# A change to a kernel

A Trainium2 kernel in raw Bass. Each change is traced through the code before it is run; then its result is given, and at the end why.

## The inputs

From the reference program:

~~~python
kernel_name = 'mk_adaln_d1_jaxref_r4_0abbfa'
_drawn_inputs = setup_inputs
def setup_inputs(seed: int=0):
    np.random.seed(seed)
    _w = jnp.asarray
    def _L0_attn_setup():
        import math
        import jax, jax.numpy as jnp
        import numpy as np
        EMB = 256
        HEADS = 16
        HEAD_DIM = EMB // HEADS
        def _srms_norm(x, eps=1e-12):
            dtype = x.dtype
            xf = x.astype(jnp.float32)
            scale = 1.0 / math.sqrt(x.shape[-1])
            n = jnp.linalg.norm(xf * scale, axis=-1, keepdims=True)
            return (xf / jnp.maximum(n, eps)).astype(dtype)
        key = jax.random.key(seed)
        ks = jax.random.split(key, 6)
        b, l = (4, 1024)
        x = jax.random.normal(ks[0], (b, l, EMB), dtype=jnp.float32)
        std = math.sqrt(2.0 / (EMB + EMB))
        Wq = jax.random.normal(ks[1], (EMB, EMB), dtype=jnp.float32) * std
        Wk = jax.random.normal(ks[2], (EMB, EMB), dtype=jnp.float32) * std
        Wv = jax.random.normal(ks[3], (EMB, EMB), dtype=jnp.float32) * std
        Wu = jax.random.normal(ks[4], (EMB, EMB), dtype=jnp.float32) * std
        Wo = jax.random.normal(ks[5], (EMB, EMB), dtype=jnp.float32) * std
        return {'x': x, 'Wq': Wq, 'Wk': Wk, 'Wv': Wv, 'Wu': Wu, 'Wo': Wo}
    _L0_attn_in = _L0_attn_setup()
    def _L0_ffn_setup():
        import jax, jax.numpy as jnp
        import numpy as np
        key = jax.random.key(seed)
        k1, k2, k3, k4 = jax.random.split(key, 4)
        B, T, M = (4, 512, 256)
        E, F = (16, 1024)
        x = jax.random.normal(k1, (B, T, M), dtype=jnp.float32) * 0.02
        Wg = jax.random.normal(k2, (M, E), dtype=jnp.float32) * 0.02
        w1 = jax.random.normal(k3, (E, M, F), dtype=jnp.float32) * 0.02
        w2 = jax.random.normal(k4, (E, F, M), dtype=jnp.float32) * 0.02
        return {'x': x, 'Wg': Wg, 'w1': w1, 'w2': w2}
    _L0_ffn_in = _L0_ffn_setup()
    _L0_c = _w((lambda *s: np.random.randn(*s).astype(np.float32) * 0.05)(4, 256))
    _L0_wmod = _w((lambda *s: np.random.randn(*s).astype(np.float32) * 0.05)(256, 6 * 256) * 256 ** (-0.5))
    _d = {'L0_attn_x': _L0_attn_in['x'], 'L0_attn_Wq': _L0_attn_in['Wq'], 'L0_attn_Wk': _L0_attn_in['Wk'], 'L0_attn_Wv': _L0_attn_in['Wv'], 'L0_attn_Wu': _L0_attn_in['Wu'], 'L0_attn_Wo': _L0_attn_in['Wo'], 'L0_ffn_Wg': _L0_ffn_in['Wg'], 'L0_ffn_w1': _L0_ffn_in['w1'], 'L0_ffn_w2': _L0_ffn_in['w2'], 'L0_c': _L0_c, 'L0_wmod': _L0_wmod}
    _x0 = _d['L0_attn_x']
    _d['L0_attn_x'] = jax.random.normal(jax.random.fold_in(jax.random.key(seed), 1), (4, 2048, 256), dtype=_x0.dtype)
    del _x0
    return _d
def setup_inputs(seed=0):
    import zlib
    import numpy as np
    out = dict(_drawn_inputs(seed))
    spreads = {}
    factors = {'L0_ffn_Wg': 8.0, 'L0_ffn_w1': 8.0, 'L0_ffn_w2': 8.0}
    for name, (base, spread) in spreads.items():
        noise = np.random.default_rng([zlib.crc32(name.encode()), seed]).standard_normal(out[name].shape)
        drawn = base * np.exp(spread * noise) if base else spread * noise
        out[name] = jnp.asarray(drawn.astype(out[name].dtype))
    for name, factor in factors.items():
        out[name] = (out[name] * factor).astype(out[name].dtype)
    return out
~~~

## The kernel

This version passes the check below. Parts that the changes do not touch are left out, as marked.

~~~python
from contextlib import ExitStack
import concourse.bass as bass
from concourse import mybir
ALU = mybir.AluOpType
ACT = mybir.ActivationFunctionType
AX = mybir.AxisListType
F32 = mybir.dt.float32
F32R = mybir.dt.float32r
BF16 = mybir.dt.bfloat16
U32 = mybir.dt.uint32
P = 128
START = 2
def n(count):
    return count + START
def adaln_block_kernel(nc, x, w_kvuq, w_o, w_gate, w_experts, c_t, w_mod, out):
    NBLK, _, XW = x.shape
    D = w_o.shape[2]
    H = D // P
    T = XW // D
    BLK = T * P
    NB = c_t.shape[2]
    PER = NBLK // NB
    E = w_gate.shape[2]
    EW = w_experts.shape[2]
    F = EW // (2 * H)
    NF = F // P
# ... lines 27 to 29 left out
    ROW = 2 * D + 8
    GATE0, TOKEN = 2 * D, 2 * D + NB
    FAR = 65536.0
    LN_EPS, RMS_FLOOR = 1e-5, 1e-12
# ... lines 34 to 39 stand in the diff
            return ctx.enter_context(nc.semaphore(name))
        bank = [ctx.enter_context(nc.psum_tensor(f"bank{i}", [P, 512], F32)) for i in range(8)]
        X = bank[0:2]
# ... lines 43 to 54 stand in the diff
        def asb(name, shape, dt=F32):
            return sb(name, shape, dt, attention)
        before = asb("before", [P, P], BF16)
# ... lines 58 to 72 left out
        c_silu = asb("c_silu", [P, H, NB])
        shift1 = asb("shift1", [P, H, NBLK])
        scale1 = asb("scale1", [P, H, NBLK])
        GA, SB, CB = range(3)
        mods = asb("mods", [P, NB, 3, D])
# ... lines 78 to 96 left out
        kv_lo = asb("kv_lo", [P, H, P], F32R)
# ... lines 98 to 109 stand in the diff
        x1 = asb("x1", [P, T, D])
# ... lines 111 to 131 left out
        picked = asb("picked", [P, T, E])
        place = asb("place", [P, T])
        over = asb("over", [P, T])
        first_slot = asb("first_slot", [P, T])
# ... lines 136 to 148 stand in the diff
        weights_in = sem("weights_in")
        x_in, xr_in = sem("x_in"), sem("xr_in")
# ... lines 151 to 165 stand in the diff
            sem(s) for s in ("att_done", "g_turned", "wo_done", "h2_turned", "logits_done", "places_done"))
        e_turned, hid_done, y_part = sem("e_turned"), sem("hid_done"), sem("y_part")
        xn_done, h_scaled, kv_hi_out, u_out, q_out, sq_out, rms_out = (
            sem(s) for s in ("xn_done", "h_scaled", "kv_hi_out", "u_out", "q_out", "sq_out", "rms_out"))
        gt_hi_out, x1_copied, h2t_out, prob_out = (
            sem(s) for s in ("gt_hi_out", "x1_copied", "h2t_out", "prob_out"))
        e_hi_out, f_hi_out, w_hi_out, factor0_out = (
            sem(s) for s in ("e_hi_out", "f_hi_out", "w_hi_out", "factor0_out"))
# ... lines 174 to 183 left out
        e_lo_done, f_lo_done, w_lo_done, factor_step, scaled_done, token_done = (
            sem(s) for s in ("e_lo_done", "f_lo_done", "w_lo_done", "factor_step", "scaled_done", "token_done"))
        stats1_seen, stats2_seen, scatter_turn = (
            sem(s) for s in ("stats1_seen", "stats2_seen", "scatter_turn"))
        rstd1_step, rstd1_done, h_lo_done, q_lo_done, rstd2_done, res_done = (
            sem(s) for s in ("rstd1_step", "rstd1_done", "h_lo_done", "q_lo_done", "rstd2_done", "res_done"))
        block = ctx.enter_context(nc.Block())
        def run_steps(eng, step, batch_end, last):
# ... lines 192 to 211 left out
        def run_experts(eng, body, last):
            body(0, 0, 0, False, True)
            body(1, 0, 1, True, True)
            with eng.Fori(1, E // 2 - 1) as pair:
                body(2 * pair, pair, 0, True, True)
                body(2 * pair + 1, pair, 1, True, True)
# ... lines 218 to 223 stand in the diff
        @block.sync
# ... lines 225 to 231 stand in the diff
                for e in range(PER):
                    sp.dma_start(slots[s * PER + e], rows[:, :, :]).then_inc(zeros_out, 16)
            def load_x(i):
                sp.wait_ge(xn_done, n(i))
                sp.dma_start(xa[:, :, :], x[i]).then_inc(x_in, 16)
            def swap_x1(j, more):
                sp.wait_ge(x1_done, n(2 * j + 2))
# ... lines 239 to 273 stand in the diff
            start_counts(pool, rstd1_step, rstd1_done, h_lo_done, q_lo_done, rstd2_done, res_done)
# ... lines 275 to 277 left out
            nc.gpsimd.memset(ident[:, :], 0.0).then_inc(tri_made, 1)
# ... lines 279 to 315 left out
            def step(i, b, r, p1, p2, p3, ahead):
# ... lines 317 to 332 left out
            def batch_end(b):
                if isinstance(b, int) and b == 0:
                    split_q(0, 0)
# ... lines 336 to 338 left out
            def scatter_rows(k):
# ... lines 340 to 344 left out
                for t in range(T):
                    nc.gpsimd.indirect_dma_start(
                        dispatched, bass.IndirectOffsetOnAxis(ap=slot_no[:, t:t + 1], axis=0),
                        rows[:, t, :], None, bounds_check=E * CAP - 1, oob_is_err=False).then_inc(rows_out, 16)
            def last(k):
                rstd_second(k)
                scatter_rows(k)
# ... lines 352 to 359 stand in the diff
                pool.wait_ge(x1_out, 16 * NBLK)
# ... lines 361 to 366 left out
            def body(e, pair, y, prev, nxt):
# ... lines 368 to 371 left out
        def _(act):
# ... lines 373 to 380 left out
            def normalise_first(i):
                act.wait_ge(rstd1_done, n(i + 1))
                act.wait_ge(h_turned, n(2 * i))
                for t in range(T):
                    ins = nc.scalar.activation(xn[:, t, :], xa[:, t, :], ACT.Identity, bias=bias1[:, t:t + 1],
                                               scale=rstd1[:, t:t + 1])
                ins.then_inc(xn_done, 1)
# ... lines 388 to 402 left out
            def kv_high(i, t):
                act.wait_ge(kv_done, n(4 * i + t + 1))
                act.wait_ge(kv_summed, n(4 * i + t - 1))
                nc.scalar.activation(k_hi[t % 2][:, :], KV[t % 2][:, 0:D], ACT.Relu)
                nc.scalar.activation(v2[t % 2][:, :, 0:P], KV[t % 2][:, D:2 * D].rearrange("p (c w) -> p c w", c=H),
                                     ACT.Copy).then_inc(kv_hi_out, 1)
# ... lines 409 to 412 left out
            def copy_x1(k):
                act.wait_ge(x1_done, n(2 * k + 2))
                act.wait_ge(rows_out, 16 * (T * k + 1))
                act.wait_ge(zeros_out, 16 * E)
                nc.scalar.activation(rows[:, :, D:2 * D], x1[:, :, :], ACT.Copy).then_inc(x1_copied, 1)
# ... lines 418 to 426 left out
            normalise_first(0)
            scale_h(0)
            def step(i, b, r, p1, p2, p3, ahead):
# ... lines 430 to 436 stand in the diff
                        act.wait_ge(ssq_sum, n(j))
# ... lines 438 to 458 stand in the diff
                    keep_q(i, j, r, 0, p2)
                if p2:
                    for c in range(H):
# ... lines 462 to 467 stand in the diff
                    silu_u(i, r, 1)
                    keep_q(i, j, r, 1, p2)
                if ahead:
# ... lines 471 to 478 left out
            def batch_end(b):
                if isinstance(b, int) and b == 0:
                    q_high(0, 0)
            def last(k):
                copy_x1(k)
# ... lines 484 to 523 stand in the diff
            start_counts(dve, stats1_done, mv1_done, var1_done, kv_lo_done, places_read,
# ... lines 525 to 531 stand in the diff
            def norm_stats_first(i):
                dve.wait_ge(x_in, 16 * (i + 1))
                for t in range(T):
                    ins = nc.vector.bn_stats(stats1[:, t, :], xa[:, t, :])
                ins.then_inc(stats1_done, 1)
                dve.wait_ge(stats1_done, n(i + 1))
                dve.sem_inc(stats1_seen, 1)
                for t in range(T):
                    ins = nc.vector.bn_aggr(mv1[:, t, :], stats1[:, t, :])
                ins.then_inc(mv1_done, 1)
                dve.wait_ge(mv1_done, n(i + 1))
# ... lines 543 to 551 stand in the diff
                                        w4_hi[:, c, :], ALU.subtract).then_inc(w4_lo_done, 1)
            dve.wait_ge(mod_t_done, 1)
            by_row = UB[:, 0:2 * H * NB].rearrange("p (a c b) -> p a c b", a=2, c=H)
            nc.vector.tensor_copy(shift1[:, :, :].rearrange("p c (b r) -> p c b r", r=PER),
                                  by_row[:, 0, :, :].unsqueeze(3).to_broadcast([P, H, NB, PER])).then_inc(mod_t_read, 1)
# ... lines 557 to 559 left out
            def kv_low(i, t):
                dve.wait_ge(kv_hi_out, n(4 * i + t + 1))
                nc.vector.scalar_tensor_tensor(out=k_lo[t % 2][:, :], in0=KV[t % 2][:, 0:D], scalar=0.0,
                                               in1=k_hi[t % 2][:, :], op0=ALU.max, op1=ALU.subtract)
                nc.vector.tensor_tensor(v2[t % 2][:, :, P:2 * P],
                                        KV[t % 2][:, D:2 * D].rearrange("p (c w) -> p c w", c=H),
                                        v2[t % 2][:, :, 0:P], ALU.subtract).then_inc(kv_lo_done, 1)
            def batch_end(b):
# ... lines 568 to 575 left out
                nc.vector.tensor_tensor(kv_a[:, :, :], kv_a[:, :, :], kv_b[:, :, :], ALU.add).then_inc(att_kv_step, 1)
                dve.wait_ge(att_kv_step, n(3 * b + 2))
                nc.vector.tensor_copy(kv_hi[:, :, :], kv_a[:, :, :]).then_inc(att_kv_step, 1)
                dve.wait_ge(att_kv_step, n(3 * b + 3))
# ... lines 580 to 586 stand in the diff
                nc.vector.tensor_copy(wog_hi[:, :, :], wog).then_inc(wog_step, 1)
                dve.wait_ge(wog_step, n(2 * b + 2))
# ... lines 589 to 615 stand in the diff
                    ins = nc.vector.bn_stats(stats2[:, t, :], x1[:, t, :])
# ... lines 617 to 689 left out
            def step(i, b, r, p1, p2, p3, ahead):
                j, k = i - PER, i - PER - 1
                if p3:
                    stats_second(k)
                if p1:
# ... lines 695 to 704 stand in the diff
                        dve.wait_ge(g_turned, n(2 * j))
                        dve.wait_ge(u_out, n(2 * j + pr + 1))
                        dve.wait_ge(sq_out, n(2 * j + pr + 1))
                        nc.vector.tensor_tensor(g[:, 2 * pr:2 * pr + 2, :].rearrange("p t d -> p (t d)"), O[pr][:, :],
                                                u_ring[:, r, 2 * pr:2 * pr + 2, :].rearrange("p t d -> p (t d)"),
                                                ALU.mult).then_inc(gated, 1)
                    nc.vector.tensor_reduce(ssq[:, :], sq[:, :, :].rearrange("p t (h w) -> p (t h) w", w=HEAD),
                                            AX.X, ALU.add).then_inc(ssq_sum, 1)
                    dve.wait_ge(ssq_sum, n(j + 1))
# ... lines 714 to 719 stand in the diff
                if p2:
# ... lines 721 to 737 left out
                if p2:
                    for pr in range(2):
# ... lines 740 to 745 left out
# ... lines 746 to 755 stand in the diff
                modulate(k)
# ... lines 757 to 773 stand in the diff
            def scale_y(e, y):
                dve.wait_ge(y_part, n(NF * (e + 1)))
                dve.wait_ge(factor_step, n((NB - 1) * (e + 1)))
                results_landed(e)
                for pr in range(2):
                    ins = nc.vector.tensor_tensor(res[y][:, 2 * pr:2 * pr + 2, :].rearrange("p t d -> p (t d)"),
                                                  Y[y][pr][:, :],
                                                  factor[:, 2 * pr:2 * pr + 2, :].rearrange("p t d -> p (t d)"), ALU.mult)
# ... lines 782 to 815 stand in the diff
            start_counts(pe, h_turned, kv_done, u_done, q_done, kv_summed, att_done, g_turned, wo_done,
                         h2_turned, logits_done, places_done, e_turned, hid_done, y_part, mod_done)
            def tile(t):
                return slice(t * P, (t + 1) * P)
            def turn(src, done):
                for c in range(H):
                    for t in range(T):
# ... lines 823 to 829 stand in the diff
                    for kk in range(H):
# ... lines 831 to 836 stand in the diff
# ... lines 837 to 842 left out
            def project_tile(i, t):
# ... lines 844 to 889 left out
            def attend(j, bj):
                pe.wait_ge(att_kv, n(bj + 1))
                pe.wait_ge(q_lo_done, n(2 * j + 2))
                for pr in range(2):
                    pe.wait_ge(x1_done, n(2 * j - 1 + pr))
                    for t in (2 * pr, 2 * pr + 1):
                        for c in range(H):
                            dst = O[pr][:, (t % 2) * D + c * P:(t % 2) * D + (c + 1) * P]
                            nc.tensor.matmul(dst, q_hi[:, c, tile(t)], kv_hi[:, c, :], start=True, stop=False)
                            nc.tensor.matmul(dst, q_hi[:, c, tile(t)], kv_lo[:, c, :], start=False, stop=False)
                            ins = nc.tensor.matmul(dst, q_lo[:, c, tile(t)], kv_hi[:, c, :], start=False, stop=True)
                    ins.then_inc(att_done, 1)
# ... lines 902 to 930 left out
            def count_places(k):
# ... lines 932 to 943 left out
                ins.then_inc(places_done, 1)
            def step(i, b, r, p1, p2, p3, ahead):
# ... lines 946 to 958 stand in the diff
                    turn_h2(k, i if p1 else None)
                if p1:
# ... lines 961 to 973 left out
                if ahead:
                    turn_xn(i + 1, j if p2 else None)
                if p3:
# ... lines 977 to 1044 stand in the diff
    import concourse.bacc as bacc
    from concourse.bass_utils import run_bass_kernel_spmd
    def halves(w):
# ... lines 1048 to 1053 left out
    w1 = np.asarray(L0_ffn_w1).reshape(experts, -1, P, hidden).transpose(0, 2, 1, 3).reshape(experts, P, -1)
    w2 = np.asarray(L0_ffn_w2).reshape(experts, -1, P, d).transpose(0, 2, 1, 3).reshape(experts, P, -1)
# ... lines 1056 to 1071 left out
~~~

## The check

Each version is built for the chip and then run in the instruction-level simulator with its race detector on. The run must end, and the outputs must be finite and agree with the reference within bounds. A version can fail by a data race, a semaphore race, a deadlock, NaN or inf, wrong values, a read of memory that it has not written, or a refusal by the build. The simulator fills memory that was never written with NaN and refuses most reads of bytes that still belong to an earlier tile.

## Change 1, to the kernel above

~~~diff
--- before.py
+++ after.py
@@ -34,6 +34,9 @@
     assert CAP == BLK and H == 2 and T == 4 and PER == 4 and D % HEAD == 0
     dispatched = nc.dram_tensor("dispatched_dram", [E * CAP, ROW], F32, kind="Internal").ap()
     slots = dispatched.rearrange("(e p t) w -> e p (t w)", p=P, t=T)
+    mod_dram = nc.dram_tensor("mod_rows_dram", [NB, 4, D], F32, kind="Internal").ap()
+    slots_rows = dispatched.rearrange("(e p t) w -> e p t w", p=P, t=T)
+    slots_h, slots_x1 = slots_rows[:, :, :, 0:D], slots_rows[:, :, :, D:ROW]
     out_blocks = out.rearrange("(i p t) d -> i p (t d)", p=P, t=T)
     with ExitStack() as ctx:
         def sem(name):
@@ -43,12 +46,13 @@
         KV = bank[2:4]
         UB, KVSUM = bank[4], bank[5]
         O = bank[6:8]
+        HID = KV + X[0:1]
         Y = [[UB, KVSUM], O]
         def sb(name, shape, dt=F32, stack=ctx):
             return stack.enter_context(nc.sbuf_tensor(name, shape, dt))
         ident = sb("ident", [P, P])
         gb_all = sb("gb_all", [P, NB, D])
-        w_raw = sb("w_raw", [P, EW])
+        w_raw = [sb("w_raw0", [P, EW]), None]
         w_hi = [sb("w_hi0", [P, EW], F32R), None]
         w_lo = [sb("w_lo0", [P, EW], F32R), None]
         attention = ExitStack()
@@ -98,12 +102,12 @@
         q_hi = asb("q_hi", [P, H, BLK], F32R)
         q_lo = asb("q_lo", [P, H, BLK], F32R)
         sq = asb("sq", [P, T, D])
-        c_wide = sq[:, :, :].rearrange("p t d -> p (t d)").rearrange("p (h b w) -> p h b w", h=H, b=NB)
         ssq = asb("ssq", [P, T * NH])
         rms = asb("rms", [P, T * NH])
         rrms = asb("rrms", [P, T * NH])
         g = asb("g", [P, T, D])
-        g_size, g_sign = g[:, 0, :], g[:, 1, :]
+        mod_rows = g[0:NB, :, :]
+        g_size, g_sign = sq[0:NB, 0, :], sq[0:NB, 1, :]
         gt_hi = asb("gt_hi", [P, H, BLK], F32R)
         gt_lo = asb("gt_lo", [P, H, BLK], F32R)
         xr = asb("xr", [P, T, D])
@@ -136,13 +140,16 @@
         slot = asb("slot", [P, T])
         slot_no = asb("slot_no", [P, T], U32)
         attention.close()
+        w_raw[1] = sb("w_raw1", [P, EW])
         w_hi[1] = sb("w_hi1", [P, EW], F32R)
         w_lo[1] = sb("w_lo1", [P, EW], F32R)
-        got = [sb(f"got{i}", [P, T, ROW]) for i in range(2)]
+        got_h = [sb(f"got_h{i}", [P, T, D]) for i in range(2)]
+        got_x1 = [sb(f"got_x1{i}", [P, T, ROW - D]) for i in range(2)]
+        GATE1, TOKEN1 = GATE0 - D, TOKEN - D
         e_hi = [sb(f"e_hi{i}", [P, H, BLK], F32R) for i in range(2)]
         e_lo = [sb(f"e_lo{i}", [P, H, BLK], F32R) for i in range(2)]
-        f_hi = [sb(f"f_hi{i}", [P, BLK], F32R) for i in range(2)]
-        f_lo = [sb(f"f_lo{i}", [P, BLK], F32R) for i in range(2)]
+        f_hi = [sb(f"f_hi{i}", [P, BLK], F32R) for i in range(3)]
+        f_lo = [sb(f"f_lo{i}", [P, BLK], F32R) for i in range(3)]
         factor = sb("factor", [P, T, D])
         res = [sb(f"res{i}", [P, T, D]) for i in range(2)]
         token_at = [sb(f"token_at{i}", [P, T], U32) for i in range(2)]
@@ -151,15 +158,16 @@
         zeros_out = sem("zeros_out")
         x1_out = sem("x1_out")
         rows_out = sem("rows_out")
-        w_in = sem("w_in")
-        got_in = [sem("got_in0"), sem("got_in1")]
+        w_in = [sem("w_in0"), sem("w_in1")]
+        h_in = [sem("h_in0"), sem("h_in1")]
+        x1_in = [sem("x1_in0"), sem("x1_in1")]
         res_out = sem("res_out")
         rows_zero, consts_pool, consts_dve = sem("rows_zero"), sem("consts_pool"), sem("consts_dve")
         tri_made = sem("tri_made")
         c_ready, mod_t_done, mod_t_read, w4_hi_done, w4_lo_done = (
             sem(s) for s in ("c_ready", "mod_t_done", "mod_t_read", "w4_hi_done", "w4_lo_done"))
-        c_spread, mod_done, mod_read, g_guard = (
-            sem(s) for s in ("c_spread", "mod_done", "mod_read", "g_guard"))
+        mod_done, g_guard, mod_rows_out, mods_in = (
+            sem(s) for s in ("mod_done", "g_guard", "mod_rows_out", "mods_in"))
         h_turned, kv_done, u_done, q_done, kv_summed = (
             sem(s) for s in ("h_turned", "kv_done", "u_done", "q_done", "kv_summed"))
         att_done, g_turned, wo_done, h2_turned, logits_done, places_done = (
@@ -218,6 +226,8 @@
             body(E - 2, E // 2 - 1, 0, True, True)
             body(E - 1, E // 2 - 1, 1, True, False)
             last(E - 1, E // 2 - 1, 1)
+        def chunk_freed(e, f):
+            return NF * e + (f - 2 if f >= 3 else (-1, 0, 0)[f])
         def start_counts(eng, *sems):
             for s in sems:
                 eng.sem_inc(s, START)
@@ -225,7 +235,7 @@
         def _(sp):
             sp.dma_start(xa[:, :, :], x[0]).then_inc(x_in, 16)
             sp.dma_start(q_ring[:, 0:2, :, :], w_kvuq).then_inc(weights_in, 16)
-            sp.dma_start(w_raw[:, 0:H * 6 * D], w_mod).then_inc(weights_in, 16)
+            sp.dma_start(w_raw[0][:, 0:H * 6 * D], w_mod).then_inc(weights_in, 16)
             sp.dma_start(wo[:, :, :], w_o).then_inc(weights_in, 16)
             sp.wait_ge(rows_zero, 1)
             def zero_slots(s):
@@ -239,35 +249,57 @@
                 sp.dma_start(out_blocks[j], x1[:, :, :]).then_inc(x1_out, 16)
                 if more:
                     sp.dma_start(xr[:, :, :], x[j + 1]).then_inc(xr_in, 16)
+            load_x(1)
+            sp.wait_ge(g_guard, 6)
+            sp.dma_start(mod_dram, mod_rows).then_inc(mod_rows_out, 16)
+            sp.wait_ge(mod_rows_out, 16)
+            sp.dma_start(mods[:, :, :, :], mod_dram[:, 0:3, :].unsqueeze(0).to_broadcast([P, NB, 3, D])).then_inc(mods_in, 16)
+            sp.dma_start(gb_all[:, :, :], mod_dram[:, 3, :].unsqueeze(0).to_broadcast([P, NB, D])).then_inc(mods_in, 16)
             with sp.Fori(0, PER) as s:
-                load_x(s + 1)
+                load_x(s + 2)
                 zero_slots(s)
             sp.dma_start(xr[:, :, :], x[0]).then_inc(xr_in, 16)
-            with sp.Fori(PER, NBLK - 1) as s:
-                load_x(s + 1)
+            sp.wait_ge(mod_done, 2)
+            sp.dma_start(w_raw[0][:, :], w_experts[0]).then_inc(w_in[0], 16)
+            with sp.Fori(PER, NBLK - 2) as s:
+                load_x(s + 2)
                 swap_x1(s - PER, True)
-            sp.wait_ge(mod_done, n(2 * NB))
-            sp.dma_start(w_raw[:, :], w_experts[0]).then_inc(w_in, 16)
-            with sp.Fori(NBLK - 1 - PER, NBLK - 1) as j:
+            with sp.Fori(NBLK - 2 - PER, NBLK - 1) as j:
                 swap_x1(j, True)
             swap_x1(NBLK - 1, False)
             sp.wait_ge(x1_out, 16 * NBLK)
             sp.wait_ge(rows_out, 16 * (NBLK * T + 1))
-            sp.dma_start(got[0][:, :, :], slots[0]).then_inc(got_in[0], 16)
-            sp.dma_start(got[1][:, :, :], slots[1]).then_inc(got_in[1], 16)
-            def load_w(e):
-                sp.wait_ge(w_hi_out, n(4 * e))
-                sp.wait_ge(w_lo_done, n(4 * e))
-                sp.dma_start(w_raw[:, :], w_experts[e]).then_inc(w_in, 16)
-            def load_rows(e, y):
-                sp.wait_ge(res_done, n(e - 1))
-                sp.dma_start(got[y][:, :, :], slots[e]).then_inc(got_in[y], 16)
-            load_w(1)
-            with sp.Fori(1, E // 2) as pair:
-                load_w(2 * pair)
-                load_rows(2 * pair, 0)
-                load_w(2 * pair + 1)
-                load_rows(2 * pair + 1, 1)
+            def load_h(e, y):
+                if not (isinstance(e, int) and e < 2):
+                    sp.wait_ge(e_turned, n(2 * (e - 1)))
+                sp.dma_start(got_h[y][:, :, :], slots_h[e]).then_inc(h_in[y], 16)
+            def load_x1(e, y):
+                if not (isinstance(e, int) and e < 2):
+                    sp.wait_ge(res_done, n(e - 1))
+                sp.dma_start(got_x1[y][:, :, :], slots_x1[e]).then_inc(x1_in[y], 16)
+            def load_w(e, y):
+                if not (isinstance(e, int) and e < 2):
+                    sp.wait_ge(w_hi_out, n(4 * (e - 1)))
+                    sp.wait_ge(w_lo_done, n(4 * (e - 1)))
+                sp.dma_start(w_raw[y][:, :], w_experts[e]).then_inc(w_in[y], 16)
+            load_h(0, 0)
+            load_w(1, 1)
+            load_h(1, 1)
+            load_x1(0, 0)
+            load_x1(1, 1)
+            load_h(2, 0)
+            load_w(2, 0)
+            with sp.Fori(1, E // 2 - 1) as pair:
+                load_x1(2 * pair, 0)
+                load_h(2 * pair + 1, 1)
+                load_w(2 * pair + 1, 1)
+                load_x1(2 * pair + 1, 1)
+                load_h(2 * pair + 2, 0)
+                load_w(2 * pair + 2, 0)
+            load_x1(E - 2, 0)
+            load_h(E - 1, 1)
+            load_w(E - 1, 1)
+            load_x1(E - 1, 1)
             sp.wait_ge(res_out, 16 * (E * T + 1))
         @block.gpsimd
         def _(pool):
@@ -352,8 +384,8 @@
             run_steps(pool, step, batch_end, last)
             def finish(e, pair, y):
                 pool.wait_ge(scaled_done, n(e + 1))
-                pool.wait_ge(got_in[y], 16 * (pair + 1))
-                nc.gpsimd.tensor_tensor(res[y][:, :, :], res[y][:, :, :], got[y][:, :, D:2 * D],
+                pool.wait_ge(x1_in[y], 16 * (pair + 1))
+                nc.gpsimd.tensor_tensor(res[y][:, :, :], res[y][:, :, :], got_x1[y][:, :, 0:D],
                                         ALU.add).then_inc(res_done, 1)
                 pool.wait_ge(token_done, n(e + 1))
                 pool.wait_ge(res_done, n(e + 1))
@@ -430,7 +462,6 @@
                 j, k = i - PER, i - PER - 1
                 if p1:
                     kv_high(i, 0)
-                    kv_high(i, 1)
                 if p2:
                     for pr in range(2):
                         act.wait_ge(att_done, n(2 * j + pr + 1))
@@ -438,21 +469,21 @@
                         nc.scalar.activation(sq[:, 2 * pr:2 * pr + 2, :].rearrange("p t d -> p (t d)"),
                                              O[pr][:, :], ACT.Square).then_inc(sq_out, 1)
                 if p1:
+                    kv_high(i, 1)
                     if p2:
                         act.wait_ge(gated, n(2 * j + 2))
                     silu_u(i, r, 0)
-                    kv_high(i, 2)
-                if p3:
-                    copy_x1(k)
                 if p2:
                     act.wait_ge(ssq_done, n(j + 1))
                     nc.scalar.activation(rms[:, :], ssq[:, :], ACT.Sqrt, scale=1.0 / HEAD).then_inc(rms_out, 1)
                 if p1:
+                    kv_high(i, 2)
+                if p3:
+                    copy_x1(k)
+                if p1:
                     kv_high(i, 3)
                 if p2 and has_next(j):
                     q_high(j + 1, (r + 1) % PER)
-                if ahead:
-                    normalise_first(i + 1)
                 if p3:
                     keep_h2t(k)
                 if p1:
@@ -462,6 +493,8 @@
                         act.wait_ge(g_turned, n(2 * j + c + 1))
                         act.wait_ge(wo_done, n(2 * j))
                         nc.scalar.activation(gt_hi[:, c, :], X[c][:, :], ACT.Copy).then_inc(gt_hi_out, 1)
+                if ahead:
+                    normalise_first(i + 1)
                 if p3:
                     exp_logits(k)
                 if p1:
@@ -484,40 +517,40 @@
                 keep_h2t(k)
                 exp_logits(k)
             run_steps(act, step, batch_end, last)
-            def split_w(e, y, piece):
-                act.wait_ge(w_in, 16 * (e + 1))
-                act.wait_ge(y_part, n(NF * (e - 1)))
+            def split_w(e, pair, y, piece):
+                act.wait_ge(w_in[y], 16 * (pair + 1))
+                act.wait_ge(hid_done if piece < 2 else y_part, n(NF * (e - 1)))
                 part = slice(piece * EW // 4, (piece + 1) * EW // 4)
-                nc.scalar.activation(w_hi[y][:, part], w_raw[:, part], ACT.Copy).then_inc(w_hi_out, 1)
-            def rows_high(e, y):
-                for c in range(H):
-                    act.wait_ge(e_turned, n(2 * e + c + 1))
-                    act.wait_ge(hid_done, n(NF * (e - 1)))
-                    nc.scalar.activation(e_hi[y][:, c, :], X[c][:, :], ACT.Copy).then_inc(e_hi_out, 1)
-            act.wait_ge(w_in, 16)
+                nc.scalar.activation(w_hi[y][:, part], w_raw[y][:, part], ACT.Copy).then_inc(w_hi_out, 1)
+            def rows_high(e, y, c):
+                act.wait_ge(e_turned, n(2 * e + c + 1))
+                act.wait_ge(hid_done, n(NF * (e - 1)))
+                nc.scalar.activation(e_hi[y][:, c, :], X[1][:, :], ACT.Copy).then_inc(e_hi_out, 1)
+            act.wait_ge(mods_in, 32)
+            act.wait_ge(w_in[0], 16)
             for piece in range(4):
                 part = slice(piece * EW // 4, (piece + 1) * EW // 4)
-                nc.scalar.activation(w_hi[0][:, part], w_raw[:, part], ACT.Copy).then_inc(w_hi_out, 1)
-            act.wait_ge(e_turned, n(1))
-            nc.scalar.activation(e_hi[0][:, 0, :], X[0][:, :], ACT.Copy).then_inc(e_hi_out, 1)
-            act.wait_ge(e_turned, n(2))
-            nc.scalar.activation(e_hi[0][:, 1, :], X[1][:, :], ACT.Copy).then_inc(e_hi_out, 1)
+                nc.scalar.activation(w_hi[0][:, part], w_raw[0][:, part], ACT.Copy).then_inc(w_hi_out, 1)
+            for c in range(H):
+                act.wait_ge(e_turned, n(c + 1))
+                nc.scalar.activation(e_hi[0][:, c, :], X[1][:, :], ACT.Copy).then_inc(e_hi_out, 1)
             def body(e, pair, y, prev, nxt):
+                next_pair = pair + 1 if y else pair
                 for f in range(NF):
                     act.wait_ge(hid_done, n(NF * e + f + 1))
-                    act.wait_ge(y_part, n(NF * e + f - 1))
-                    nc.scalar.activation(f_hi[f % 2][:, :], KV[f % 2][:, :], ACT.Relu).then_inc(f_hi_out, 1)
-                    if nxt and f % 2 == 1:
-                        split_w(e + 1, 1 - y, f // 2)
-                    if f == 2:
+                    act.wait_ge(y_part, n(chunk_freed(e, f)))
+                    nc.scalar.activation(f_hi[f % 3][:, :], HID[f % 3][:, :], ACT.Relu).then_inc(f_hi_out, 1)
+                    if nxt and f < 4:
+                        split_w(e + 1, next_pair, 1 - y, f)
+                    if f == 3:
                         act.wait_ge(scaled_done, n(e))
-                        act.wait_ge(got_in[y], 16 * (pair + 1))
+                        act.wait_ge(x1_in[y], 16 * (pair + 1))
                         for t in range(T):
                             ins = nc.scalar.activation(factor[:, t, :], gb_all[:, 0, :], ACT.Copy,
-                                                       scale=got[y][:, t, GATE0:GATE0 + 1])
+                                                       scale=got_x1[y][:, t, GATE1:GATE1 + 1])
                         ins.then_inc(factor0_out, 1)
-                    if nxt and f == NF - 1:
-                        rows_high(e + 1, 1 - y)
+                    if nxt and f in (5, 7):
+                        rows_high(e + 1, 1 - y, (f - 5) // 2)
             run_experts(act, body, lambda e, pair, y: None)
         @block.vector
         def _(dve):
@@ -525,7 +558,7 @@
                          att_kv, att_kv_step, wog_step, wog_done, gated, ssq_sum, ssq_done, rrms_done, g_done,
                          gt_lo_done, x1_done, stats2_done, mv2_done, var2_done, xc_done, h2_done,
                          route_step, shifted_done, chosen_done, slot_step, slots_done,
-                         e_lo_done, f_lo_done, w_lo_done, factor_step, scaled_done, token_done, mod_read)
+                         e_lo_done, f_lo_done, w_lo_done, factor_step, scaled_done, token_done)
             nc.vector.memset(exponent[:, :], -0.5).then_inc(consts_dve, 1)
             nc.vector.memset(ones[:, :], 1.0).then_inc(consts_dve, 1)
             nc.vector.memset(seen[:, :], 0.0).then_inc(consts_dve, 1)
@@ -543,9 +576,6 @@
                 nc.vector.tensor_scalar(neg_mean1[:, :], mv1[:, :, 0], -1.0, None, ALU.mult)
                 nc.vector.tensor_scalar(var1[:, :], mv1[:, :, 1], LN_EPS, None, ALU.add).then_inc(var1_done, 1)
             norm_stats_first(0)
-            dve.wait_ge(c_ready, 1)
-            nc.vector.tensor_copy(c_wide,
-                                  c_silu[:, :, :].unsqueeze(3).to_broadcast([P, H, NB, P])).then_inc(c_spread, 1)
             for c in range(H):
                 dve.wait_ge(w4_hi_done, c + 1)
                 nc.vector.tensor_tensor(w4_lo[:, c, :], q_ring[:, c, :, :].rearrange("p h w -> p (h w)"),
@@ -580,7 +610,7 @@
                 nc.vector.tensor_tensor(kv_lo[:, :, :], kv_a[:, :, :], kv_hi[:, :, :],
                                         ALU.subtract).then_inc(att_kv, 1)
                 dve.wait_ge(wo_done, n(2 * PER * b))
-                dve.wait_ge(g_guard, 6 * NB)
+                dve.wait_ge(mods_in, 32)
                 ga = mods[:, b, GA, :].unsqueeze(1).to_broadcast([P, H, D])
                 nc.vector.tensor_tensor(wog, wo[:, :, :], ga, ALU.mult).then_inc(wog_step, 1)
                 dve.wait_ge(wog_step, n(2 * b + 1))
@@ -589,27 +619,21 @@
                 nc.vector.tensor_tensor(wog_lo[:, :, :], wog, wog_hi[:, :, :],
                                         ALU.subtract).then_inc(wog_done, 1)
             def make_mods():
-                guards = 0
-                for b in range(NB):
-                    for half in range(2):
-                        dve.wait_ge(mod_done, n(2 * b + half + 1))
-                        g_psum, s_psum = (O[half][:, 0:D], O[half][:, D:2 * D]) if half == 0 else (
-                            O[half][:, D:2 * D], O[half][:, 0:D])
-                        g_out = gb_all[:, b, :] if half else mods[:, b, GA, :]
-                        if guards:
-                            dve.wait_ge(g_guard, guards)
-                        nc.vector.tensor_scalar(g_size, g_psum, 0.25, None, ALU.max)
-                        nc.vector.tensor_scalar(g_sign, g_psum, 0.0, 2.0, ALU.is_ge,
-                                                ALU.mult).then_inc(g_guard, 1)
-                        nc.vector.tensor_scalar(mods[:, b, CB if half else SB, :], s_psum,
-                                                1.0 if half else 0.0, None, ALU.add).then_inc(mod_read, 1)
-                        dve.wait_ge(g_guard, guards + 1)
-                        nc.vector.scalar_tensor_tensor(out=g_size, in0=g_psum, scalar=-1.0, in1=g_size,
-                                                       op0=ALU.mult, op1=ALU.max).then_inc(g_guard, 1)
-                        dve.wait_ge(g_guard, guards + 2)
-                        nc.vector.scalar_tensor_tensor(out=g_out, in0=g_sign, scalar=-1.0, in1=g_size,
-                                                       op0=ALU.add, op1=ALU.mult).then_inc(g_guard, 1)
-                        guards += 3
+                for half in range(2):
+                    dve.wait_ge(mod_done, half + 1)
+                    halves = O[half][0:NB, 0:D], O[half][0:NB, D:2 * D]
+                    g_psum, s_psum = halves[half], halves[1 - half]
+                    nc.vector.tensor_scalar(g_size, g_psum, 0.25, None, ALU.max)
+                    nc.vector.tensor_scalar(g_sign, g_psum, 0.0, 2.0, ALU.is_ge, ALU.mult).then_inc(g_guard, 1)
+                    nc.vector.tensor_scalar(mod_rows[:, 1 + half, :], s_psum, 1.0 if half else 0.0, None, ALU.add)
+                    dve.wait_ge(g_guard, 3 * half + 1)
+                    nc.vector.scalar_tensor_tensor(out=g_size, in0=g_psum, scalar=-1.0, in1=g_size,
+                                                   op0=ALU.mult, op1=ALU.max).then_inc(g_guard, 1)
+                    dve.wait_ge(g_guard, 3 * half + 2)
+                    nc.vector.scalar_tensor_tensor(out=mod_rows[:, 3 * half, :], in0=g_sign, scalar=-1.0, in1=g_size,
+                                                   op0=ALU.add, op1=ALU.mult).then_inc(g_guard, 1)
+                    dve.wait_ge(g_guard, 3 * half + 3)
+            make_mods()
             def stats_second(k):
                 dve.wait_ge(x1_done, n(2 * k + 2))
                 for t in range(T):
@@ -695,10 +719,6 @@
                     kv_low(i, 0)
                 if p3:
                     centre(k)
-                if p1:
-                    kv_low(i, 1)
-                if ahead:
-                    norm_stats_first(i + 1)
                 if p2:
                     for pr in range(2):
                         dve.wait_ge(att_done, n(2 * j + pr + 1))
@@ -714,6 +734,10 @@
                     nc.vector.tensor_scalar(ssq[:, :], ssq[:, :], HEAD * RMS_FLOOR ** 2, None,
                                             ALU.max).then_inc(ssq_done, 1)
                 if p1:
+                    kv_low(i, 1)
+                if ahead:
+                    norm_stats_first(i + 1)
+                if p1:
                     kv_low(i, 2)
                 if p3:
                     modulate(k)
@@ -746,10 +770,6 @@
                         nc.vector.tensor_tensor(x1[:, 2 * pr:2 * pr + 2, :].rearrange("p t d -> p (t d)"), O[pr][:, :],
                                                 xr[:, 2 * pr:2 * pr + 2, :].rearrange("p t d -> p (t d)"),
                                                 ALU.add).then_inc(x1_done, 1)
-            def batch_end_all(b):
-                if isinstance(b, int) and b == 0:
-                    make_mods()
-                batch_end(b)
             def last(k):
                 stats_second(k)
                 centre(k)
@@ -757,17 +777,16 @@
                 shift_logits(k)
                 choose(k)
                 number_slots(k)
-            run_steps(dve, step, batch_end_all, last)
+            run_steps(dve, step, batch_end, last)
             def split_w(e, y, piece):
                 dve.wait_ge(w_hi_out, n(4 * e + piece + 1))
                 part = slice(piece * EW // 4, (piece + 1) * EW // 4)
-                nc.vector.tensor_tensor(w_lo[y][:, part], w_raw[:, part], w_hi[y][:, part],
+                nc.vector.tensor_tensor(w_lo[y][:, part], w_raw[y][:, part], w_hi[y][:, part],
                                         ALU.subtract).then_inc(w_lo_done, 1)
-            def rows_low(e, y):
-                for c in range(H):
-                    dve.wait_ge(e_hi_out, n(2 * e + c + 1))
-                    nc.vector.tensor_tensor(e_lo[y][:, c, :], X[c][:, :], e_hi[y][:, c, :],
-                                            ALU.subtract).then_inc(e_lo_done, 1)
+            def rows_low(e, y, c):
+                dve.wait_ge(e_hi_out, n(2 * e + c + 1))
+                nc.vector.tensor_tensor(e_lo[y][:, c, :], X[1][:, :], e_hi[y][:, c, :],
+                                        ALU.subtract).then_inc(e_lo_done, 1)
             def results_landed(e):
                 if not (isinstance(e, int) and e < 2):
                     dve.wait_ge(res_out, 16 * (T * (e - 1) + 1))
@@ -782,34 +801,35 @@
                 ins.then_inc(scaled_done, 1)
             for piece in range(4):
                 split_w(0, 0, piece)
-            rows_low(0, 0)
+            for c in range(H):
+                rows_low(0, 0, c)
             def body(e, pair, y, prev, nxt):
                 for f in range(NF):
                     dve.wait_ge(f_hi_out, n(NF * e + f + 1))
-                    nc.vector.scalar_tensor_tensor(out=f_lo[f % 2][:, :], in0=KV[f % 2][:, :], scalar=0.0,
-                                                   in1=f_hi[f % 2][:, :], op0=ALU.max,
+                    nc.vector.scalar_tensor_tensor(out=f_lo[f % 3][:, :], in0=HID[f % 3][:, :], scalar=0.0,
+                                                   in1=f_hi[f % 3][:, :], op0=ALU.max,
                                                    op1=ALU.subtract).then_inc(f_lo_done, 1)
-                    if nxt and f % 2 == 1:
-                        split_w(e + 1, 1 - y, f // 2)
-                    if prev and f == 0:
+                    if nxt and f < 4:
+                        split_w(e + 1, 1 - y, f)
+                    if prev and f == 2:
                         scale_y(e - 1, 1 - y)
-                    if f == 2:
-                        dve.wait_ge(got_in[y], 16 * (pair + 1))
+                    if f == 3:
+                        dve.wait_ge(x1_in[y], 16 * (pair + 1))
                         results_landed(e)
-                        nc.vector.tensor_scalar(token_at[y][:, :], got[y][:, :, TOKEN], FAR, None,
+                        nc.vector.tensor_scalar(token_at[y][:, :], got_x1[y][:, :, TOKEN1], FAR, None,
                                                 ALU.add).then_inc(token_done, 1)
-                    if 3 <= f < 3 + NB - 1:
-                        row = f - 2
+                    if 4 <= f < 4 + NB - 1:
+                        row = f - 3
                         dve.wait_ge(factor0_out, n(e + 1))
                         dve.wait_ge(factor_step, n((NB - 1) * e + row - 1))
                         for t in range(T):
                             ins = nc.vector.scalar_tensor_tensor(
                                 out=factor[:, t, :], in0=gb_all[:, row, :],
-                                scalar=got[y][:, t, GATE0 + row:GATE0 + row + 1],
+                                scalar=got_x1[y][:, t, GATE1 + row:GATE1 + row + 1],
                                 in1=factor[:, t, :], op0=ALU.mult, op1=ALU.add)
                         ins.then_inc(factor_step, 1)
-                    if nxt and f == NF - 1:
-                        rows_low(e + 1, 1 - y)
+                    if nxt and f in (5, 7):
+                        rows_low(e + 1, 1 - y, (f - 5) // 2)
             run_experts(dve, body, lambda e, pair, y: scale_y(e, y))
         @block.tensor
         def _(pe):
@@ -823,7 +843,7 @@
                         ins = nc.tensor.transpose(X[c][:, tile(t)], src[:, t, c * P:(c + 1) * P], ident[:, :])
                     ins.then_inc(done, 1)
             pe.wait_ge(c_ready, 1)
-            wm = w_raw[:, 0:H * 6 * D].rearrange("p (k w) -> p k w", k=H)
+            wm = w_raw[0][:, 0:H * 6 * D].rearrange("p (k w) -> p k w", k=H)
             for a in range(2):
                 for c in range(H):
                     at = (a * H + c) * NB
@@ -831,6 +851,12 @@
                         ins = nc.tensor.matmul(UB[:, at:at + NB], wm[:, kk, a * D + c * P:a * D + (c + 1) * P],
                                                c_silu[:, kk, :], start=(kk == 0), stop=(kk == H - 1))
             ins.then_inc(mod_t_done, 1)
+            for half in range(2):
+                for kk in range(H):
+                    ins = nc.tensor.matmul(O[half][0:NB, :], c_silu[:, kk, :],
+                                           wm[:, kk, 2 * D * (half + 1):2 * D * (half + 2)],
+                                           start=(kk == 0), stop=(kk == H - 1))
+                ins.then_inc(mod_done, 1)
             def turn_xn(i, j):
                 pe.wait_ge(xn_done, n(i + 1))
                 if j is None:
@@ -946,13 +972,13 @@
                 j, k = i - PER, i - PER - 1
                 if p1:
                     project_tile(i, 0)
+                if p2:
+                    attend(j, b - 1)
+                if p1:
                     project_tile(i, 1)
                     sum_kv(i, b, r, 0)
-                if p2:
-                    attend(j, b - 1)
-                if p1:
+                    project_tile(i, 2)
                     sum_kv(i, b, r, 1)
-                    project_tile(i, 2)
                     project_tile(i, 3)
                     sum_kv(i, b, r, 2)
                 if p3:
@@ -977,68 +1003,59 @@
                     count_places(k)
                 if p2:
                     project_out(j, b - 1, k if p3 else None)
-            def batch_end(b):
-                if isinstance(b, int) and b == 0:
-                    spread_mods()
-            def spread_mods():
-                pe.wait_ge(c_spread, 1)
-                for b in range(NB):
-                    for half in range(2):
-                        if b:
-                            pe.wait_ge(mod_read, n(2 * b - 1 + half))
-                            pe.wait_ge(g_guard, 6 * b - 4 + 3 * half)
-                        for kk in range(H):
-                            ins = nc.tensor.matmul(O[half][:, :], c_wide[:, kk, b, :],
-                                                   wm[:, kk, 2 * D * (half + 1):2 * D * (half + 2)],
-                                                   start=(kk == 0), stop=(kk == H - 1))
-                        ins.then_inc(mod_done, 1)
-                pe.wait_ge(g_guard, 6 * NB)
-                pe.wait_ge(mod_read, n(2 * NB))
             def last(k):
                 turn_h2(k, None)
                 logits(k, None)
                 count_places(k)
-            run_steps(pe, step, batch_end, last)
-            def turn_rows(e, pair, y):
-                pe.wait_ge(got_in[y], 16 * (pair + 1))
-                pe.wait_ge(e_lo_done, n(2 * e))
-                turn(got[y], e_turned)
+            run_steps(pe, step, lambda b: None, last)
+            def turn_rows(e, pair, y, c):
+                pe.wait_ge(h_in[y], 16 * (pair + 1))
+                pe.wait_ge(e_lo_done, n(2 * e + c))
+                for t in range(T):
+                    ins = nc.tensor.transpose(X[1][:, tile(t)], got_h[y][:, t, c * P:(c + 1) * P], ident[:, :])
+                ins.then_inc(e_turned, 1)
             def hidden(e, y, f):
-                pe.wait_ge(f_lo_done, n(NF * e + f - 1))
+                pe.wait_ge(f_lo_done, n(chunk_freed(e, f)))
                 m = 0
                 for w, a in ((w_hi, e_hi), (w_lo, e_hi), (w_hi, e_lo)):
                     w1 = w[y][:, 0:H * F].rearrange("p (c f) -> p c f", c=H)
                     for c in range(H):
-                        ins = nc.tensor.matmul(KV[f % 2][:, :], w1[:, c, f * P:(f + 1) * P], a[y][:, c, :],
+                        ins = nc.tensor.matmul(HID[f % 3][:, :], w1[:, c, f * P:(f + 1) * P], a[y][:, c, :],
                                                start=(m == 0), stop=(m == 3 * H - 1))
                         m += 1
                 ins.then_inc(hid_done, 1)
             def partial_y(e, y, f):
                 pe.wait_ge(f_lo_done, n(NF * e + f + 1))
+                if f == 0:
+                    pe.wait_ge(w_lo_done, n(4 * e + 4))
+                    pe.wait_ge(scaled_done, n(e - 1))
                 for t in range(T):
                     dst = Y[y][t // 2][:, (t % 2) * D:(t % 2 + 1) * D]
                     m = 0
                     for a, w in ((f_hi, w_hi), (f_hi, w_lo), (f_lo, w_hi)):
                         w2 = w[y][:, H * F:2 * H * F].rearrange("p (f d) -> p f d", f=NF)
-                        ins = nc.tensor.matmul(dst, a[f % 2][:, tile(t)], w2[:, f, :],
+                        ins = nc.tensor.matmul(dst, a[f % 3][:, tile(t)], w2[:, f, :],
                                                start=(f == 0 and m == 0 and t % 2 == 0),
                                                stop=(f == NF - 1 and m == 2), skip_group_check=True)
                         m += 1
                 ins.then_inc(y_part, 1)
-            turn_rows(0, 0, 0)
+            for c in range(H):
+                turn_rows(0, 0, 0, c)
             def body(e, pair, y, prev, nxt):
                 pe.wait_ge(e_lo_done, n(2 * e + 2))
-                pe.wait_ge(w_lo_done, n(4 * e + 4))
+                pe.wait_ge(w_lo_done, n(4 * e + 2))
                 for f in range(NF):
                     hidden(e, y, f)
-                    if f == 1 and prev:
-                        pe.wait_ge(scaled_done, n(e - 1))
-                    if f:
-                        partial_y(e, y, f - 1)
-                    if f == NF - 2 and nxt:
-                        turn_rows(e + 1, pair + 1 if y else pair, 1 - y)
+                    if f >= 2:
+                        partial_y(e, y, f - 2)
+                    elif prev:
+                        partial_y(e - 1, 1 - y, NF - 2 + f)
+                    if nxt and f in (4, 6):
+                        turn_rows(e + 1, pair + 1 if y else pair, 1 - y, (f - 4) // 2)
+            def last_shares(e, pair, y):
+                partial_y(e, y, NF - 2)
                 partial_y(e, y, NF - 1)
-            run_experts(pe, body, lambda e, pair, y: None)
+            run_experts(pe, body, last_shares)
 def kernel(L0_attn_x, L0_attn_Wq, L0_attn_Wk, L0_attn_Wv, L0_attn_Wu, L0_attn_Wo, L0_ffn_Wg, L0_ffn_w1,
            L0_ffn_w2, L0_c, L0_wmod):
     import numpy as np
~~~

### Trace

1. Hunks in the diff's order.
 - DRAM: `mod_dram`, `slots_h`, `slots_x1` added.
 - Banks: `HID = KV + X[0:1]`, three hidden-layer banks. `w_raw` becomes a pair, the second after `attention.close()`.
 - `c_wide` goes. `mod_rows` is `g[0:NB]`; `g_size`/`g_sign` move to `sq[0:NB]`.
 - `got` splits into `got_h`/`got_x1`; `f_hi`/`f_lo` become three deep.
 - Semaphores: `w_in`, `h_in`, `x1_in` paired; `c_spread`, `mod_read` go; `mod_rows_out`, `mods_in` come.
 - SP: `load_x` runs one block further ahead, the modulation rows go through DRAM, and expert loads are reordered.
 - Pool: `finish` reads `got_x1`.
 - ACT and DVE: steps reordered, expert loops on three chunks, `make_mods` hoisted and reduced to two halves.
 - PE: the modulation matmuls move up beside `mod_t_done`; `spread_mods` goes; `attend` moves; `partial_y` trails by two.

2. SP block loads. NBLK = 4·2048/512 = 16. `load_x(1)`, then s = 0..3 loads 2..5, then s = 4..13 loads 6..15 and swaps 0..9; the last loop swaps 10..14, then 15. Counts are complete. Can the lead starve a step? `load_x(s + 2)` waits for `normalise_first(s+1)`, which ACT does in step s. That normalisation needs block s+1, loaded one iteration earlier; `xr` for step s came from `swap_x1(s-1-PER)`, also earlier. No cycle appears.

3. Modulation matmuls on PE. `O[half][0:NB, :]` takes `c_silu[:, kk, :]` of NB = 4 columns and 512 moving columns: a legal shape filling one bank. `pe.wait_ge(c_ready, 1)` stands above and the preceding `wm` matmuls use the same operands. Each half ends with `ins.then_inc(mod_done, 1)`.

4. Readers of `mod_done`. The old DVE wait was `dve.wait_ge(mod_done, n(2 * b + half + 1))`; the new one is `dve.wait_ge(mod_done, half + 1)`, so thresholds 1 and 2. Where does the semaphore start? PE still executes `start_counts(pe, h_turned, ... y_part, mod_done)`. That line lies between the hunk ending at old line 815 and the one beginning at 823, so it is unchanged. `start_counts` does `eng.sem_inc(s, START)` with `START = 2`. Thus `mod_done` is 2 before any matmul, 3 after half 0 and 4 after half 1.

5. What the waits then guarantee. Half 0 needs 1 and half 1 needs 2; both are met by the starting increment alone. Is another wait covering? DVE passes `dve.wait_ge(mod_t_done, 1)` first, raw and on a semaphore absent from the start list, so it is real. It fires on the last UB matmul, which PE issues before the O matmuls. It orders nothing after itself. DVE then copies out of UB, lines 557 to 559 are left out, and `make_mods()` runs. If those unseen lines are like the copy beside them, they read UB, and `mod_t_read` is a signal from DVE, not from PE. No printed wait connects `nc.vector.tensor_scalar(g_size, g_psum, 0.25, None, ALU.max)` to the matmul that wrote `O[0]`.

6. The schedule at that point. PE proceeds straight from UB to four 512-column fp32 matmuls, two per bank. DVE needs a short copy or two before reading `O[0][0:4, 0:256]`. So the read falls near or inside the matmuls, in the same bank and quadrant. The Trainium skill's PSUM page states that a TensorE write against a VectorE read of one bank and quadrant is a collision, unarbitrated, and that a semaphore must guard it. Even if timing separates them, the accesses are unordered. Half 1 reads `O[1]` likewise, perhaps before any write, which could also show as NaN.

7. Could this be a semaphore race instead? All increments of `mod_done` come from PE, the start first and the matmuls later. The wait for 1 is met by the first increment, with no decrement or competing engine. The fault is a threshold too low, so the unordered memory access is the direct effect.

8. SP also uses `sp.wait_ge(mod_done, 2)` before overwriting `w_raw[0]`. This wait is empty too. Earlier waits on `xn_done` up to n(5) do cover it: normalising block i+1 follows `h_turned` on PE for an earlier block, later in PE's queue than the modulation matmuls, and PE matmuls complete in program order. That overwrite closes through the chain.

9. `mod_rows` through DRAM. `g_guard` has three increments per half; both halves end at 6, and its waits were raw in the old code as well. SP waits for 6 before storing. Row 0 (GA) and row 1 (SB) come from half 0; row 2 (CB) and row 3 (gb) from half 1. The DVE writes of row `1 + half` carry no increment, but they precede the later incremented ops on the in-order DVE, behind two guard waits. `mod_rows_out` is waited before the broadcast reads, and DVE waits `mods_in` at 32 before using `mods`. The first `g` writes for attention also follow that wait.

10. Expert chunks. `chunk_freed(e,0)` = 8e−1 matches chunk 6 of the previous expert in `HID[0]`; f = 1 gives 8e for chunk 7; f = 2 gives 8e, more than chunk 5 needs; f = 3 gives 8e+1, chunk 0. PE issues `partial_y(e-1, .., 7)` at f = 1, before ACT's f = 2 needs it. No cycle.

11. Rows for the next expert use `X[1]` only, at f = 4 and 6. The second turn waits for `e_lo_done` of the first, which DVE writes at f = 5 after hidden 5. `HID[2]` is `X[0]`, now free of turns. `scale_y` at f = 2 waits for `y_part` of 8e, issued at f = 1, and ACT's `factor` write at f = 3 waits for `scaled_done`. `load_h(2, 0)` waits for both turns of expert 0. These close.

12. Weighing. The expert pipeline and block prefetch hold up. The waits on `mod_done` do not: they are satisfied at start-up, on every schedule, leaving DVE's reads of `O[0]` and `O[1]` unordered with PE's writes. The race detector should report this early, before the values spread. NaN or an unwritten read is the next likeliest form, if DVE reaches a bank ahead of PE. The forecast is a data race on bank 6.

Verdict before the run: it fails with a data race (chance of passing: 4 in 100).

### Result

The version read memory that it had not written, or went out of bounds.

~~~text
RuntimeError: Attempt to read data for psum tensor bank6 (id: 7) accessed memory that's uninitialized
~~~

## Trying a fix

Step 5 found it: `bank6` is `O[0]`, and half 0's wait for 1 passes on the starting count of 2, before its matmul writes. DVE needs counts 3 and 4. Step 8's `sp.wait_ge(mod_done, 2)` has the same slip and needs 4.

~~~diff
--- before.py
+++ after.py
@@ -260,5 +260,5 @@
                 zero_slots(s)
             sp.dma_start(xr[:, :, :], x[0]).then_inc(xr_in, 16)
-            sp.wait_ge(mod_done, 2)
+            sp.wait_ge(mod_done, n(2))
             sp.dma_start(w_raw[0][:, :], w_experts[0]).then_inc(w_in[0], 16)
             with sp.Fori(PER, NBLK - 2) as s:
@@ -621,5 +621,5 @@
             def make_mods():
                 for half in range(2):
-                    dve.wait_ge(mod_done, half + 1)
+                    dve.wait_ge(mod_done, n(half + 1))
                     halves = O[half][0:NB, 0:D], O[half][0:NB, D:2 * D]
                     g_psum, s_psum = halves[half], halves[1 - half]
~~~

PE raises `mod_done` to 3 after the matmuls into `O[0]` and to 4 after those into `O[1]`, so each DVE read follows its writes and SP waits for exactly the final count. PE's modulation matmuls need nothing from `make_mods`, so no cycle appears. What remains is a second fault behind this early stop, in the reordered attention steps or the expert pipeline, where some lines are left out. The recounted chains close, so passing is likely. Chance of passing: 86 in 100.

The patched version passed the check.

The run confirms that counts 3 and 4 cure the fault, on the schedule simulated; the patched version was not run on a chip. No order beyond the intended waits is added, and nothing of the change is given up. Taking `mod_done` out of `start_counts` would serve as well. SP's new threshold was not tested alone: the chain in step 8 already covers that overwrite.

## Why change 1 failed

The deciding rule comes from the code: where a wait guards a read of what is still to be written, its threshold must lie above the semaphore's starting count. Before the change, `n(2 * b + half + 1)` kept it there. A chip could be harmed too: by the Trainium skill's PSUM page nothing resets PSUM between kernels of one process, so DVE could take stale data, and overlapping TensorE writes and VectorE accesses in one bank and quadrant raise `PSUM_COLLISION`.

The trace in hindsight. Steps 4 and 5 hold; step 12 chose the wrong form. It said "The race detector should report this early" and ranked the unwritten read second, without checking which report comes first. Step 6 put the DVE read "near or inside the matmuls", yet in the printed order nothing before those matmuls writes `O`, and DVE is released by the UB matmul issued ahead of them. An early read there meets never-written bytes, which the check refuses. Step 6 saw this for `O[1]` only, as "perhaps before any write", and named only NaN as its form.

Step 8's chain is sound in outline. Step 10 misplaces one need: `chunk_freed(e, 1)` is 8e, so ACT already waits for `partial_y(e - 1, .., 7)` at f = 1, not first at f = 2. PE issues it right after `hidden(e, y, 1)` without waiting for that ACT step, so its finding of no cycle stands.

To carry over. When a change renumbers the waits on a semaphore, compare each new threshold with the count that start-up code gives it; if that count already meets the wait, the guarded PSUM bank has no earlier writer and the reader runs before the guarded matmuls are issued, expect an unwritten read ahead of a race report.
